# A change to a kernel

A Trainium2 kernel in Tile for eight cores. Each change is traced through the code before it is run; then its result is given, and at the end why.

## The inputs

From the reference program:

~~~python
kernel_name = 'mk_adaln_d1_jaxref_r8_ef8d47'
~~~

The reference program's inputs, by name, type and shape, before any split over the cores:

~~~text
L0_attn_x: bfloat16 [16, 256, 128]
L0_attn_inW_f: bfloat16 [512, 128]
L0_attn_convW_f: bfloat16 [256, 1, 4]
L0_attn_convB_f: bfloat16 [256]
L0_attn_xpW_f: bfloat16 [40, 256]
L0_attn_dtW_f: bfloat16 [256, 8]
L0_attn_dtB_f: bfloat16 [256]
L0_attn_Alog_f: bfloat16 [256, 16]
L0_attn_Dp_f: bfloat16 [256]
L0_attn_outW_f: bfloat16 [128, 256]
L0_attn_inW_b: bfloat16 [512, 128]
L0_attn_convW_b: bfloat16 [256, 1, 4]
L0_attn_convB_b: bfloat16 [256]
L0_attn_xpW_b: bfloat16 [40, 256]
L0_attn_dtW_b: bfloat16 [256, 8]
L0_attn_dtB_b: bfloat16 [256]
L0_attn_Alog_b: bfloat16 [256, 16]
L0_attn_Dp_b: bfloat16 [256]
L0_attn_outW_b: bfloat16 [128, 256]
L0_ffn_router_w: bfloat16 [8, 128]
L0_ffn_w1: bfloat16 [8, 128, 256]
L0_ffn_w2: bfloat16 [8, 256, 128]
L0_c: bfloat16 [16, 128]
L0_wmod: bfloat16 [128, 768]
~~~

## The kernel

This version passes the check below. Lines that stand in the diff are not repeated here, as marked.

~~~python
from concourse import mybir
import concourse.bass as bass
AF = mybir.ActivationFunctionType
ALU = mybir.AluOpType
# ... lines 5 to 11 stand in the diff
def kernel(tc, ins, outs):
    nc = tc.nc
    I = {k[3:]: v for k, v in ins.items()}
    out = outs[0]
    S = ("f", "b")
    W = lambda name, s: I[f"attn_{name}_{s}"]
    with tc.sbuf_pool(name="const", bufs=1) as cp, \
            tc.sbuf_pool(name="work", bufs=1) as wp, \
            tc.tile_pool(name="scratch", bufs=1, space=bass.MemoryType.DRAM) as dp, \
            tc.tile_pool(name="psum", bufs=2, space=bass.MemoryType.PSUM) as pp:
        def big(name):
            return pp.tile([128, 1024], F32, name=name, tag="big")
        def acc(name):
# ... lines 25 to 322 stand in the diff
                n = 0
                for i in range(2):
                    for c in range(2):
                        nc.tensor.matmul(ps[:, 128 * j:128 * j + 128],
# ... lines 327 to 333 stand in the diff
            mv2 = wp.tile([128, 2, 2], F32, name=f"mv2_{b}")
            for j in range(2):
                nc.vector.bn_stats(st2[:, j, :], x1[:, j, :])
                nc.vector.bn_aggr(mv2[:, j, :], st2[:, j, :])
            ve2 = wp.tile([128, 2], F32, name=f"ve2_{b}")
# ... lines 339 to 361 stand in the diff
            for j in range(2):
                nc.vector.max(mx[:, j, :], lg[:, j, :])
                nc.vector.max_index(ix[:, j, :], mx[:, j, :], lg[:, j, :])
            nc.vector.tensor_copy(ixf[:], ix[:, :, 0:2])
            dd = wp.tile([128, 2], F32, name=f"dd_{b}")
# ... lines 367 to 372 stand in the diff
            wf = wp.tile([128, 2, 2, 8], F32, name=f"wf_{b}")
            for j in range(2):
                for k in range(2):
                    nc.vector.tensor_scalar(wf[:, k, j, :], iota8[:], ixf[:, j, k:k + 1], ww[:, k, j:j + 1],
# ... lines 377 to 422 stand in the diff
~~~

## The check

Each version is built for the chip and then run in the instruction-level simulator with its race detector on. The run must end, and the outputs must be finite and agree with the reference within bounds. A version can fail by a data race, a semaphore race, a deadlock, NaN or inf, wrong values, a read of memory that it has not written, or a refusal by the build. The simulator fills memory that was never written with NaN and refuses most reads of bytes that still belong to an earlier tile. Tile gives a tile its slot at its first write; tiles of one tag take their slots in the order in which the code first writes them, while other ready work may be reordered; a deadlock over slots is found when the kernel is built.

## Change 1, to the kernel above

~~~diff
--- before.py
+++ after.py
@@ -5,7 +5,7 @@
 BF = mybir.dt.bfloat16
 F32 = mybir.dt.float32
 U32 = mybir.dt.uint32
-LAG = 4
+LAG = 5
 def input_shard_spec():
     ax = ("core_a", "core_b", "hbm")
     return {"L0_attn_x": (ax, None, None), "L0_c": (ax, None)}
@@ -25,298 +25,367 @@
             return pp.tile([128, 512], F32, name=name, tag="acc")
         def misc(name):
             return pp.tile([128, 512], F32, name=name, tag="misc")
+        def k1(shape, dt, name):
+            return wp.tile(shape, dt, name=name, tag="k1", bufs=14)
+        rowsA = cp.tile([6, 128], BF, name="rowsA")
+        rowsB = cp.tile([8, 128], BF, name="rowsB")
         x_sb = cp.tile([128, 4, 128], BF, name="x_sb")
-        for b in range(2):
-            nc.sync.dma_start(out=x_sb[:, 2 * b:2 * b + 2, :],
-                              in_=I["attn_x"][b, :, :].rearrange("(p j) d -> p j d", j=2))
-        rows = cp.tile([14, 128], BF, name="rows")
-        nc.scalar.dma_start(out=rows[12:14, :], in_=I["c"][:, :])
+        cw = cp.tile([128, 4, 4], BF, name="cw")
         wmod = cp.tile([128, 768], BF, name="wmod")
-        nc.scalar.dma_start(out=wmod[:], in_=I["wmod"][:, :])
-        cw = cp.tile([128, 4, 4], BF, name="cw")
-        inw = {}
-        for i, s in enumerate(S):
-            nc.scalar.dma_start(out=cw[:, 2 * i:2 * i + 2, :],
-                                in_=W("convW", s)[:, :, :].rearrange("(c p) o k -> p c (o k)", p=128))
-            inw[s] = cp.tile([128, 4, 128], BF, name=f"inw_{s}")
+        al = cp.tile([128, 4, 16], BF, name="al")
+        inw, xpn, dtn, own = {}, {}, {}, {}
+        for s in S:
+            inw[s] = k1([128, 4, 128], BF, f"inw_{s}")
+            xpn[s] = cp.tile([40, 256], BF, name=f"xpn_{s}")
+            dtn[s] = cp.tile([128, 2, 8], BF, name=f"dtn_{s}")
+            own[s] = cp.tile([128, 256], BF, name=f"own_{s}")
+        def ld_cw(eng, i):
+            eng.dma_start(out=cw[:, 2 * i:2 * i + 2, :],
+                          in_=W("convW", S[i])[:, :, :].rearrange("(c p) o k -> p c (o k)", p=128))
+        def ld_row(eng, t, r, ap):
+            eng.dma_start(out=t[r:r + 2, :], in_=ap.rearrange("(c p) -> c p", c=2))
+        def ld_inw(s):
             nc.sync.dma_start(out=inw[s][:], in_=W("inW", s)[:, :].rearrange("(c p) d -> p c d", p=128))
-        for i, s in enumerate(S):
-            for j, nm in enumerate(("convB", "dtB", "Dp")):
-                r = i * 6 + j * 2
-                nc.sync.dma_start(out=rows[r:r + 2, :], in_=W(nm, s)[:].rearrange("(c p) -> c p", c=2))
-        xpn, dtn, alog, own = {}, {}, {}, {}
-        al = cp.tile([128, 4, 16], BF, name="al")
-        for i, s in enumerate(S):
-            xpn[s] = cp.tile([40, 256], BF, name=f"xpn_{s}")
+        def ld_small(i):
+            s = S[i]
             nc.sync.dma_start(out=xpn[s][:], in_=W("xpW", s)[:, :])
-            dtn[s] = cp.tile([128, 2, 8], BF, name=f"dtn_{s}")
             nc.sync.dma_start(out=dtn[s][:], in_=W("dtW", s)[:, :].rearrange("(c p) r -> p c r", p=128))
-            nc.sync.dma_start(out=al[:, 2 * i:2 * i + 2, :],
-                              in_=W("Alog", s)[:, :].rearrange("(c p) n -> p c n", p=128))
+            nc.sync.dma_start(out=al[:, 2 * i:2 * i + 2, :], in_=W("Alog", s)[:, :].rearrange("(c p) n -> p c n", p=128))
+        nc.sync.dma_start(out=x_sb[:].rearrange("p (b j) d -> p b (j d)", b=2),
+                          in_=I["attn_x"][:, :, :].rearrange("b (p j) d -> p b (j d)", j=2))
+        ld_cw(nc.scalar, 0)
+        ld_inw("f")
+        nc.gpsimd.dma_start(out=rowsA[4:6, :], in_=I["c"][:, :])
+        nc.sync.dma_start(out=wmod[:], in_=I["wmod"][:, :])
+        ld_row(nc.gpsimd, rowsA, 0, W("convB", "f")[:])
+        ld_row(nc.gpsimd, rowsA, 2, W("dtB", "f")[:])
+        ld_small(0)
+        ld_cw(nc.sync, 1)
+        ld_inw("b")
+        ld_small(1)
+        for r, (nm, s) in enumerate((("convB", "b"), ("dtB", "b"), ("Dp", "f"), ("Dp", "b"))):
+            ld_row(nc.sync, rowsB, 2 * r, W(nm, s)[:])
         for s in S:
-            own[s] = cp.tile([128, 256], BF, name=f"own_{s}")
             nc.sync.dma_start(out=own[s][:], in_=W("outW", s)[:, :])
         rw = cp.tile([8, 128], BF, name="rw")
         nc.sync.dma_start(out=rw[:], in_=I["ffn_router_w"][:, :])
         w1 = cp.tile([128, 8, 256], BF, name="w1")
-        nc.sync.dma_start(out=w1[:], in_=I["ffn_w1"][:, :, :].rearrange("e d f -> d e f"))
-        w2 = cp.tile([128, 8, 2, 128], BF, name="w2")
-        for e in range(8):
-            nc.sync.dma_start(out=w2[:, e, :, :], in_=I["ffn_w2"][e, :, :].rearrange("(c p) d -> p c d", p=128))
+        w2 = cp.tile([128, 16, 128], BF, name="w2")
         ones = cp.tile([128, 128], F32, name="ones")
         nc.vector.memset(ones[:], 1.0)
-        ident = cp.tile([128, 128], BF, name="ident")
-        identf = cp.tile([128, 128], F32, name="identf")
-        nc.gpsimd.affine_select(ident[:], ones[:], pattern=[[1, 128]], compare_op=ALU.is_equal,
-                                fill=0.0, base=0, channel_multiplier=-1)
-        nc.gpsimd.affine_select(identf[:], ones[:], pattern=[[1, 128]], compare_op=ALU.is_equal,
-                                fill=0.0, base=0, channel_multiplier=-1)
-        iota8 = cp.tile([128, 8], F32, name="iota8")
-        nc.gpsimd.iota(iota8[:], pattern=[[1, 8]], base=0, channel_multiplier=0,
-                       allow_small_or_imprecise_dtypes=True)
-        nhalf = cp.tile([128, 4], F32, name="nhalf")
-        nc.vector.memset(nhalf[:], -0.5)
+        warm = wp.tile([128, 512], BF, name="warm", tag="h_", bufs=3)
+        nc.vector.memset(warm[:], 0.0)
         hpad = cp.tile([128, 2, 262], BF, name="hpad")
         nc.vector.memset(hpad[:, :, 0:3], 0.0)
         nc.vector.memset(hpad[:, :, 259:262], 0.0)
-        diagc = cp.tile([128, 4, 4, 128], BF, name="diagc", tag="p4", bufs=4)
-        for i in range(2):
-            nc.gpsimd.affine_select(diagc[:, 2 * i:2 * i + 2, :, :].rearrange("p a k e -> p (a k) e"),
+        nhalf = cp.tile([128, 4], F32, name="nhalf")
+        nc.vector.memset(nhalf[:], -0.5)
+        ident = cp.tile([128, 128], BF, name="ident")
+        identf = cp.tile([128, 128], F32, name="identf")
+        for t in (ident, identf):
+            nc.gpsimd.affine_select(t[:], ones[:], pattern=[[1, 128]], compare_op=ALU.is_equal,
+                                    fill=0.0, base=0, channel_multiplier=-1)
+        pw = big("ps_warm")
+        for _ in range(10):
+            nc.tensor.matmul(pw[:, 0:512], lhsT=warm[:, 0:128], rhs=warm[:], start=True, stop=True)
+        diagc = {}
+        def mk_diagc(i):
+            diagc[i] = wp.tile([128, 2, 4, 128], BF, name=f"diagc{i}", tag="k2", bufs=2)
+            nc.gpsimd.affine_select(diagc[i][:].rearrange("p a k e -> p (a k) e"),
                                     cw[:, 2 * i:2 * i + 2, :].rearrange("p a k -> p (a k)").unsqueeze(2).to_broadcast([128, 8, 128]),
                                     pattern=[[0, 8], [1, 128]], compare_op=ALU.is_equal,
                                     fill=0.0, base=0, channel_multiplier=-1)
-        wmodf = cp.tile([128, 768], F32, name="wmodf", tag="p4", bufs=4)
-        nc.vector.tensor_copy(wmodf[:], wmod[:])
+        mk_diagc(0)
+        st = wp.tile([128, 4, 6], F32, name="st")
+        mv = wp.tile([128, 4, 2], F32, name="mv")
+        ve = wp.tile([128, 4], F32, name="ve")
+        rstd = wp.tile([128, 4], F32, name="rstd")
+        for j in range(4):
+            nc.vector.bn_stats(st[:, j, :], x_sb[:, j, :])
+            nc.vector.bn_aggr(mv[:, j, :], st[:, j, :])
+        nc.vector.tensor_scalar_add(ve[:], mv[:, :, 1], 1e-5)
+        nc.gpsimd.tensor_tensor(rstd[:], ve[:], nhalf[:], ALU.pow)
+        A = cp.tile([128, 4, 16], F32, name="A")
+        def mk_A(i):
+            ea = wp.tile([128, 32], F32, name=f"ea{i}")
+            nc.scalar.activation(ea[:], al[:, 2 * i:2 * i + 2, :].rearrange("p a n -> p (a n)"), AF.Exp)
+            nc.vector.tensor_scalar_mul(A[:, 2 * i:2 * i + 2, :].rearrange("p a n -> p (a n)"), ea[:], -1.0)
+        vecA = cp.tile([128, 4], F32, name="vecA")
+        vecB = cp.tile([128, 8], F32, name="vecB")
+        csil = cp.tile([128, 2], F32, name="csil")
         ps = misc("ps_rows")
-        nc.tensor.matmul(ps[:, 0:14], lhsT=rows[:], rhs=ident[0:14, 0:14], start=True, stop=True)
-        vec = cp.tile([128, 12], F32, name="vec")
-        csil = cp.tile([128, 2], F32, name="csil")
-        nc.scalar.activation(csil[:], ps[:, 12:14], AF.Silu)
-        nc.vector.tensor_copy(vec[:], ps[:, 0:12])
-        convB = lambda i, c: vec[:, 6 * i + c:6 * i + c + 1]
-        dtB = lambda i, c: vec[:, 6 * i + 2 + c:6 * i + 3 + c]
-        Dp = lambda i, c: vec[:, 6 * i + 4 + c:6 * i + 5 + c]
+        nc.tensor.matmul(ps[:, 0:6], lhsT=rowsA[:], rhs=ident[0:6, 0:6], start=True, stop=True)
+        nc.scalar.activation(csil[:], ps[:, 4:6], AF.Silu)
+        nc.vector.tensor_copy(vecA[:], ps[:, 0:4])
+        convB = lambda i, c: vecA[:, c:c + 1] if i == 0 else vecB[:, c:c + 1]
+        dtB = lambda i, c: vecA[:, 2 + c:3 + c] if i == 0 else vecB[:, 2 + c:3 + c]
+        Dp = lambda i, c: vecB[:, 4 + 2 * i + c:5 + 2 * i + c]
+        cs3 = cp.tile([128, 3, 2], BF, name="cs3")
+        cr = wp.tile([128, 2, 2], F32, name="cr")
+        nc.vector.tensor_copy(cs3[:, 0, :], csil[:])
+        nc.vector.tensor_sub(cr[:, 0, :], csil[:], cs3[:, 0, :])
+        nc.vector.tensor_copy(cs3[:, 1, :], cr[:, 0, :])
+        nc.vector.tensor_sub(cr[:, 1, :], cr[:, 0, :], cs3[:, 1, :])
+        nc.vector.tensor_copy(cs3[:, 2, :], cr[:, 1, :])
         ps = misc("ps_mod")
         for j in range(6):
-            nc.tensor.matmul(ps[:, 2 * j:2 * j + 2], lhsT=wmodf[:, 128 * j:128 * j + 128], rhs=csil[:],
-                             start=True, stop=True)
+            for k in range(3):
+                nc.tensor.matmul(ps[:, 2 * j:2 * j + 2], lhsT=wmod[:, 128 * j:128 * j + 128], rhs=cs3[:, k, :],
+                                 start=(k == 0), stop=(k == 2))
         mod = cp.tile([128, 12], F32, name="mod")
         nc.vector.tensor_copy(mod[:], ps[:, 0:12])
         sc1 = cp.tile([128, 4], F32, name="sc1")
         nc.vector.tensor_scalar_add(sc1[:, 0:2], mod[:, 2:4], 1.0)
-        nc.vector.tensor_scalar_add(sc1[:, 2:4], mod[:, 8:10], 1.0)
         sa = lambda b: mod[:, b:b + 1]
         sb = lambda b: mod[:, 6 + b:7 + b]
-        gt = cp.tile([128, 3, 4], F32, name="gt")
-        gates = cp.tile([128, 4], F32, name="gates")
-        for i, col in enumerate((4, 10)):
-            g = mod[:, col:col + 2]
-            sl = slice(2 * i, 2 * i + 2)
-            nc.vector.tensor_scalar(gt[:, 0, sl], g, 0.0, 2.0, ALU.is_ge, ALU.mult)
-            nc.vector.tensor_scalar(gt[:, 0, sl], gt[:, 0, sl], -1.0, None, ALU.add)
-            nc.vector.tensor_mul(gt[:, 1, sl], g, gt[:, 0, sl])
-            nc.vector.tensor_scalar(gt[:, 1, sl], gt[:, 1, sl], 0.25, None, ALU.max)
-            nc.vector.tensor_mul(gates[:, sl], gt[:, 1, sl], gt[:, 0, sl])
-        st = wp.tile([128, 4, 6], F32, name="st")
-        mv = wp.tile([128, 4, 2], F32, name="mv")
-        for j in range(4):
-            nc.vector.bn_stats(st[:, j, :], x_sb[:, j, :])
-            nc.vector.bn_aggr(mv[:, j, :], st[:, j, :])
-        ve = wp.tile([128, 4], F32, name="ve")
-        rstd = wp.tile([128, 4], F32, name="rstd")
-        nc.vector.tensor_scalar_add(ve[:], mv[:, :, 1], 1e-5)
-        nc.gpsimd.tensor_tensor(rstd[:], ve[:], nhalf[:], ALU.pow)
-        xh = wp.tile([128, 4, 128], BF, name="xh")
-        for j in range(4):
-            nc.vector.tensor_scalar(xh[:, j, :], x_sb[:, j, :], mv[:, j, 0:1], rstd[:, j:j + 1],
-                                    ALU.subtract, ALU.mult)
-        ps = acc("ps_xT")
-        for j in range(4):
-            nc.tensor.matmul(ps[:, 128 * j:128 * j + 128], lhsT=xh[:, j, :], rhs=ident[:], start=True, stop=True)
-        for b in range(2):
-            nc.vector.tensor_scalar(hpad[:, b, 3:259].rearrange("p (t j) -> p j t", j=2),
-                                    ps[:, 256 * b:256 * b + 256].rearrange("p (j t) -> p j t", j=2),
-                                    sc1[:, b:b + 1], sa(b), ALU.mult, ALU.add)
         cxw, zw, xpT, dtT = {}, {}, {}, {}
-        for i, s in enumerate(S):
-            cxw[s] = cp.tile([128, 2, 4, 128], BF, name=f"cxw_{s}", tag="p4", bufs=4)
-            pb = big("ps_cx")
-            for c in range(2):
-                nc.tensor.matmul(pb[:, 512 * c:512 * c + 512], lhsT=inw[s][:, c, :],
-                                 rhs=diagc[:, 2 * i + c, :, :].rearrange("p k e -> p (k e)"), start=True, stop=True)
-            nc.scalar.copy(cxw[s][:, 0, :, :].rearrange("p k e -> p (k e)"), pb[:, 0:512])
-            nc.vector.tensor_copy(cxw[s][:, 1, :, :].rearrange("p k e -> p (k e)"), pb[:, 512:1024])
+        def prep_conv(i):
+            s = S[i]
+            cxw[s] = cp.tile([128, 2, 4, 128], BF, name=f"cxw_{s}")
+            for c in range(2):
+                ps = acc("ps_cx")
+                nc.tensor.matmul(ps[:], lhsT=inw[s][:, c, :], rhs=diagc[i][:, c, :, :].rearrange("p k e -> p (k e)"),
+                                 start=True, stop=True)
+                (nc.scalar.copy if c == 0 or i == 1 else nc.vector.tensor_copy)(
+                    cxw[s][:, c, :, :].rearrange("p k e -> p (k e)"), ps[:])
+        def prep_small(i):
+            s = S[i]
+            xpT[s] = cp.tile([128, 2, 48], BF, name=f"xpT_{s}")
+            dtT[s] = cp.tile([8, 256], BF, name=f"dtT_{s}")
+            nc.vector.memset(xpT[s][:, :, 24:32], 0.0)
+            ps = misc("ps_xp")
+            for c in range(2):
+                nc.tensor.matmul(ps[:, 40 * c:40 * c + 40], lhsT=xpn[s][:, 128 * c:128 * c + 128],
+                                 rhs=ident[0:40, 0:40], start=True, stop=True)
+            for c in range(2):
+                nc.tensor.matmul(ps[0:8, 128 + 128 * c:256 + 128 * c], lhsT=dtn[s][:, c, :], rhs=ident[:],
+                                 start=True, stop=True)
+            pv = ps[:, 0:80].rearrange("p (c e) -> p c e", c=2)
+            nc.scalar.copy(xpT[s][:, :, 0:24], pv[:, :, 0:24])
+            nc.scalar.copy(xpT[s][:, :, 32:48], pv[:, :, 24:40])
+            nc.scalar.copy(dtT[s][:], ps[0:8, 128:384])
+        def prep_z(s):
             zw[s] = cp.tile([128, 256], BF, name=f"zw_{s}")
             ps = misc("ps_zw")
             for c in range(2):
                 nc.tensor.matmul(ps[:, 128 * c:128 * c + 128], lhsT=inw[s][:, 2 + c, :], rhs=ident[:],
                                  start=True, stop=True)
             nc.scalar.copy(zw[s][:], ps[:, 0:256])
-            xpT[s] = cp.tile([128, 2, 40], BF, name=f"xpT_{s}")
-            dtT[s] = cp.tile([8, 256], BF, name=f"dtT_{s}")
-            ps = misc("ps_xp")
-            for c in range(2):
-                nc.tensor.matmul(ps[:, 40 * c:40 * c + 40], lhsT=xpn[s][:, 128 * c:128 * c + 128],
-                                 rhs=ident[0:40, 0:40], start=True, stop=True)
-            for c in range(2):
-                nc.tensor.matmul(ps[0:8, 128 + 128 * c:256 + 128 * c], lhsT=dtn[s][:, c, :], rhs=ident[:],
-                                 start=True, stop=True)
-            nc.vector.tensor_copy(xpT[s][:].rearrange("p c e -> p (c e)"), ps[:, 0:80])
-            nc.scalar.copy(dtT[s][:], ps[0:8, 128:384])
-        u, sz = {}, {}
-        for i, s in enumerate(S):
+        mk_A(0)
+        prep_conv(0)
+        prep_small(0)
+        def ln1(b):
+            xh = wp.tile([128, 2, 128], BF, name=f"xh{b}")
+            for j in range(2):
+                q = 2 * b + j
+                nc.vector.tensor_scalar(xh[:, j, :], x_sb[:, q, :], mv[:, q, 0:1], rstd[:, q:q + 1],
+                                        ALU.subtract, ALU.mult)
+            ps = misc("ps_xT")
+            for j in range(2):
+                nc.tensor.matmul(ps[:, 128 * j:128 * j + 128], lhsT=xh[:, j, :], rhs=ident[:], start=True, stop=True)
+            nc.vector.tensor_scalar(hpad[:, b, 3:259].rearrange("p (t j) -> p j t", j=2),
+                                    ps[:, 0:256].rearrange("p (j t) -> p j t", j=2),
+                                    sc1[:, b:b + 1], sa(b), ALU.mult, ALU.add)
+        u, sz, delta, duT, dtt, dB, cbc = {}, {}, {}, {}, {}, {}, {}
+        for s in S:
+            for c in range(2):
+                u[s, c] = cp.tile([128, 512], BF, name=f"u_{s}{c}")
+                delta[s, c] = cp.tile([128, 512], F32, name=f"delta_{s}{c}")
+                sz[s, c] = cp.tile([128, 512], BF, name=f"sz_{s}{c}")
+        def st_u(i, b):
+            s = S[i]
             for c in range(2):
                 ps = acc("ps_u")
                 for k in range(4):
                     o = k if s == "f" else 6 - k
-                    nc.tensor.matmul(ps[:], lhsT=cxw[s][:, c, k, :], rhs=hpad[:, :, o:o + 256],
+                    nc.tensor.matmul(ps[:, 0:256], lhsT=cxw[s][:, c, k, :], rhs=hpad[:, b, o:o + 256],
                                      start=(k == 0), stop=(k == 3))
-                u[s, c] = cp.tile([128, 512], BF, name=f"u_{s}{c}")
-                nc.scalar.activation(u[s, c][:], ps[:], AF.Silu, bias=convB(i, c))
-        Bt, dtt, cbc = {}, {}, {}
-        for i, s in enumerate(S):
-            ps = misc("ps_dt")
-            for c in range(2):
-                nc.tensor.matmul(ps[0:8, :], lhsT=xpT[s][:, c, 0:8], rhs=u[s, c][:], start=(c == 0), stop=(c == 1))
-            dtt[s] = cp.tile([8, 512], BF, name=f"dtt_{s}")
-            nc.vector.tensor_copy(dtt[s][:], ps[0:8, :])
+                nc.scalar.activation(u[s, c][:, 256 * b:256 * b + 256], ps[:, 0:256], AF.Silu, bias=convB(i, c))
+        def st_proj(i, b, split):
+            s = S[i]
+            ub = [u[s, c][:, 256 * b:256 * b + 256] for c in range(2)]
+            ps = misc("ps_dc")
+            for c in range(2):
+                nc.tensor.matmul(ps[0:48, 0:256], lhsT=xpT[s][:, c, :], rhs=ub[c], start=(c == 0), stop=(c == 1))
+            dtt[s, b] = cp.tile([8, 256], BF, name=f"dtt_{s}{b}")
+            nc.vector.tensor_copy(dtt[s, b][:], ps[0:8, 0:256])
+            ct = cp.tile([48, 256], BF, name=f"ct_{s}{b}")
+            nc.vector.tensor_copy(ct[32:48, :], ps[32:48, 0:256])
+            cd = dp.tile([16, 256], BF, name=f"cd_{s}{b}")
+            nc.sync.dma_start(out=cd[:], in_=ct[32:48, :])
+            cbc[s, b] = cp.tile([128, 16, 256], BF, name=f"cbc_{s}{b}", tag="cbc", bufs=3)
+            for g in range(split):
+                n = 16 // split
+                nc.sync.dma_start(out=cbc[s, b][:, n * g:n * g + n, :],
+                                  in_=cd[n * g:n * g + n, :].unsqueeze(0).to_broadcast([128, n, 256]))
             ps = misc("ps_B")
-            for tb in range(4):
+            for k in range(2):
                 for c in range(2):
-                    nc.tensor.matmul(ps[:, 16 * tb:16 * tb + 16], lhsT=u[s, c][:, 128 * tb:128 * tb + 128],
+                    nc.tensor.matmul(ps[:, 16 * k:16 * k + 16], lhsT=ub[c][:, 128 * k:128 * k + 128],
                                      rhs=xpT[s][:, c, 8:24], start=(c == 0), stop=(c == 1))
-            Bt[s] = cp.tile([128, 4, 16], BF, name=f"Bt_{s}")
-            nc.vector.tensor_copy(Bt[s][:].rearrange("p a n -> p (a n)"), ps[:, 0:64])
-            ps = acc("ps_C")
-            for c in range(2):
-                nc.tensor.matmul(ps[0:16, :], lhsT=xpT[s][:, c, 24:40], rhs=u[s, c][:], start=(c == 0), stop=(c == 1))
-            ct = cp.tile([16, 512], BF, name=f"ct_{s}")
-            nc.vector.tensor_copy(ct[:], ps[0:16, :])
-            cd = dp.tile([16, 512], BF, name=f"cd_{s}")
-            nc.sync.dma_start(out=cd[:], in_=ct[:])
-            for b in range(2):
-                cbc[s, b] = cp.tile([128, 16, 256], BF, name=f"cbc_{s}{b}", tag="cbc", bufs=3)
-                nc.sync.dma_start(out=cbc[s, b][:],
-                                  in_=cd[:, 256 * b:256 * b + 256].unsqueeze(0).to_broadcast([128, 16, 256]))
-        for i, s in enumerate(S):
-            for c in range(2):
-                ps = acc("ps_z")
+            Bt = cp.tile([128, 2, 16], BF, name=f"Bt_{s}{b}")
+            nc.vector.tensor_copy(Bt[:].rearrange("p a n -> p (a n)"), ps[:, 0:32])
+            for k in range(2):
+                dB[s, 2 * b + k] = cp.tile([128, 16, 128], BF, name=f"dB_{s}{2 * b + k}", tag="dB", bufs=6)
+            for g in range(split):
+                n = 16 // split
+                for k in range(2):
+                    nc.gpsimd.affine_select(dB[s, 2 * b + k][:, n * g:n * g + n, :],
+                                            Bt[:, k, n * g:n * g + n].unsqueeze(2).to_broadcast([128, n, 128]),
+                                            pattern=[[0, n], [1, 128]], compare_op=ALU.is_equal,
+                                            fill=0.0, base=0, channel_multiplier=-1)
+        def st_delta(i, b):
+            s = S[i]
+            for c in range(2):
+                ps = acc("ps_v")
+                nc.tensor.matmul(ps[:, 0:256], lhsT=dtT[s][:, 128 * c:128 * c + 128], rhs=dtt[s, b][:],
+                                 start=True, stop=True)
+                nc.scalar.activation(delta[s, c][:, 256 * b:256 * b + 256], ps[:, 0:256], AF.Softplus, bias=dtB(i, c))
+        def st_du(i, b, eng):
+            s = S[i]
+            duT[s, b] = cp.tile([128, 2, 256], BF, name=f"duT_{s}{b}")
+            du = []
+            for c in range(2):
+                d = wp.tile([128, 256], BF, name=f"du{c}", tag=f"du{c}", bufs=2)
+                eng.tensor_mul(d[:], delta[s, c][:, 256 * b:256 * b + 256], u[s, c][:, 256 * b:256 * b + 256])
+                du.append(d)
+            ps = misc("ps_duT")
+            for c in range(2):
+                for k in range(2):
+                    nc.tensor.matmul(ps[:, 256 * k + 128 * c:256 * k + 128 * c + 128],
+                                     lhsT=du[c][:, 128 * k:128 * k + 128], rhs=ident[:], start=True, stop=True)
+            nc.vector.tensor_copy(duT[s, b][:].rearrange("p a d -> p (a d)"), ps[:])
+        def st_z(s):
+            for c in range(2):
+                ps = misc("ps_z")
                 nc.tensor.matmul(ps[:], lhsT=zw[s][:, 128 * c:128 * c + 128], rhs=hpad[:, :, 3:259],
                                  start=True, stop=True)
-                sz[s, c] = cp.tile([128, 512], BF, name=f"sz_{s}{c}")
                 nc.scalar.activation(sz[s, c][:], ps[:], AF.Silu)
-        delta, duT = {}, {}
-        for i, s in enumerate(S):
-            for c in range(2):
-                ps = acc("ps_v")
-                nc.tensor.matmul(ps[:], lhsT=dtT[s][:, 128 * c:128 * c + 128], rhs=dtt[s][:], start=True, stop=True)
-                delta[s, c] = cp.tile([128, 512], F32, name=f"delta_{s}{c}")
-                nc.scalar.activation(delta[s, c][:], ps[:], AF.Softplus, bias=dtB(i, c))
-        for i, s in enumerate(S):
-            du = [None, None]
-            for c in range(2):
-                du[c] = cp.tile([128, 512], BF, name=f"du_{s}{c}")
-                nc.vector.tensor_mul(du[c][:], delta[s, c][:], u[s, c][:])
-            duT[s] = cp.tile([128, 4, 256], BF, name=f"duT_{s}")
-            for h in range(2):
-                ps = misc("ps_duT")
-                for k in range(2):
-                    tb = 2 * h + k
-                    for c in range(2):
-                        nc.tensor.matmul(ps[:, 256 * k + 128 * c:256 * k + 128 * c + 128],
-                                         lhsT=du[c][:, 128 * tb:128 * tb + 128], rhs=ident[:], start=True, stop=True)
-                nc.vector.tensor_copy(duT[s][:, 2 * h:2 * h + 2, :].rearrange("p a d -> p (a d)"), ps[:])
-        ea = cp.tile([128, 64], F32, name="ea")
-        nc.scalar.activation(ea[:], al[:].rearrange("p a n -> p (a n)"), AF.Exp)
-        A = cp.tile([128, 4, 16], F32, name="A")
-        nc.vector.tensor_scalar_mul(A[:].rearrange("p a n -> p (a n)"), ea[:], -1.0)
-        dB = {}
-        for s in S:
-            for b in range(2):
-                for k in range(2):
-                    tb = 2 * b + k
-                    dB[s, tb] = cp.tile([128, 16, 128], BF, name=f"dB_{s}{tb}", tag="dB", bufs=6)
-                    nc.gpsimd.affine_select(dB[s, tb][:], Bt[s][:, tb, :].unsqueeze(2).to_broadcast([128, 16, 128]),
-                                            pattern=[[0, 16], [1, 128]], compare_op=ALU.is_equal,
-                                            fill=0.0, base=0, channel_multiplier=-1)
-        dgD = cp.tile([128, 4, 128], BF, name="dgD")
-        for i in range(2):
-            for c in range(2):
-                nc.vector.tensor_scalar(dgD[:, 2 * i + c, :], ident[:], Dp(i, c), None, ALU.mult)
-        owT = cp.tile([128, 2, 2, 2, 128], BF, name="owT")
-        hga = cp.tile([128, 2], F32, name="hga")
-        nc.vector.tensor_scalar_mul(hga[:], gates[:, 0:2], 0.5)
         for b in range(2):
-            for i, s in enumerate(S):
-                ows = wp.tile([128, 256], BF, name=f"ows{b}{i}")
-                nc.vector.tensor_scalar(ows[:], own[s][:], hga[:, b:b + 1], None, ALU.mult)
-                ps = misc("ps_ow")
-                for c in range(2):
-                    nc.tensor.matmul(ps[:, 128 * c:128 * c + 128], lhsT=ows[:, 128 * c:128 * c + 128], rhs=ident[:],
-                                     start=True, stop=True)
-                nc.scalar.copy(owT[:, b, i, :, :].rearrange("p c o -> p (c o)"), ps[:, 0:256])
-        gbb = cp.tile([128, 2, 128], F32, name="gbb")
+            ln1(b)
+            st_u(0, b)
+            st_proj(0, b, 4 if b == 0 else 1)
         for b in range(2):
-            dg = wp.tile([128, 128], F32, name=f"dg{b}")
-            nc.vector.tensor_scalar(dg[:], identf[:], gates[:, 2 + b:3 + b], None, ALU.mult)
-            ps = misc("ps_gb")
-            nc.tensor.matmul(ps[:, 0:128], lhsT=ones[:], rhs=dg[:], start=True, stop=True)
-            nc.scalar.copy(gbb[:, b, :], ps[:, 0:128])
-        rT = cp.tile([128, 8], F32, name="rT")
-        ps = misc("ps_rT")
-        nc.tensor.matmul(ps[:, 0:8], lhsT=rw[:], rhs=ident[0:8, 0:8], start=True, stop=True)
-        nc.vector.tensor_copy(rT[:], ps[:, 0:8])
+            st_delta(0, b)
+            st_du(0, b, nc.vector)
         groups = [(i, c, g) for i in range(2) for c in range(2) for g in range(4)]
         dA, yps, yg = {}, {}, {}
-        order = []
-        for q in range(16 + LAG):
-            if q < 16:
-                order.append((q, 0))
-            if q >= LAG:
-                order.append((q - LAG, 1))
+        dgD = cp.tile([128, 4, 128], BF, name="dgD")
         cnt = [0]
+        def exps(q):
+            i, c, g = groups[q]
+            s = S[i]
+            t = wp.tile([128, 2, 4, 256], F32, name="dA", tag="dA", bufs=LAG + 2)
+            dA[q] = t
+            rc = 0 if s == "f" else 255
+            nc.vector.memset(t[:, :, :, rc:rc + 1], 0.0)
+            lo = 1 if s == "f" else 0
+            src = delta[s, c][:].rearrange("p (b t) -> p b t", b=2)
+            for bs in ((slice(0, 1), slice(1, 2)) if q == 0 else (slice(0, 2),)):
+                for k in range(4):
+                    nc.scalar.activation(t[:, bs, k, lo:lo + 255], src[:, bs, lo:lo + 255], AF.Exp,
+                                         scale=A[:, 2 * i + c, 4 * g + k:4 * g + k + 1])
         def scan_group(q, b):
             i, c, g = groups[q]
             s = S[i]
-            if b == 0:
-                t = wp.tile([128, 2, 4, 256], F32, name="dA", tag="dA", bufs=LAG + 2)
-                dA[q] = t
-                rc = 0 if s == "f" else 255
-                nc.vector.memset(t[:, :, :, rc:rc + 1], 0.0)
-                lo = 1 if s == "f" else 0
-                src = delta[s, c][:].rearrange("p (b t) -> p b t", b=2)
-                for k in range(4):
-                    nc.scalar.activation(t[:, :, k, lo:lo + 255], src[:, :, lo:lo + 255], AF.Exp,
-                                         scale=A[:, 2 * i + c, 4 * g + k:4 * g + k + 1])
             t = dA[q]
             pb = big("ps_dbu")
             pv = pb[:].rearrange("p (n t) -> p n t", n=4)
             for h in range(2):
                 for k in range(2):
-                    tb = 2 * b + k
                     nc.tensor.matmul(pv[:, 2 * h:2 * h + 2, 128 * k:128 * k + 128],
-                                     lhsT=duT[s][:, tb, 128 * c:128 * c + 128],
-                                     rhs=dB[s, tb][:, 4 * g + 2 * h:4 * g + 2 * h + 2, :], start=True, stop=True)
-            h_ = wp.tile([128, 1024], BF, name="h_", tag="h_", bufs=4)
+                                     lhsT=duT[s, b][:, k, 128 * c:128 * c + 128],
+                                     rhs=dB[s, 2 * b + k][:, 4 * g + 2 * h:4 * g + 2 * h + 2, :], start=True, stop=True)
+            h_ = wp.tile([128, 1024], BF, name="h_", tag="h_", bufs=3)
             a_ = t[:, b, :, :].rearrange("p n t -> p (n t)")
             if s == "f":
-                nc.vector.tensor_tensor_scan(h_[:], a_, pb[:], 0.0, ALU.mult, ALU.add)
+                nsp = 4 if (q, b) == (0, 0) else 1
+                for k in range(nsp):
+                    sl = slice(1024 // nsp * k, 1024 // nsp * (k + 1))
+                    nc.vector.tensor_tensor_scan(h_[:, sl], a_[:, sl], pb[:, sl], 0.0, ALU.mult, ALU.add)
             else:
                 nc.vector.tensor_tensor_scan(h_[:, ::-1], a_[:, ::-1], pb[:, ::-1], 0.0, ALU.mult, ALU.add)
             hc = wp.tile([128, 1024], BF, name="hc", tag="hc", bufs=4)
             cnt[0] += 1
-            eng = nc.vector if (cnt[0] % 5 == 0 or cnt[0] == 32) else nc.gpsimd
+            eng = nc.vector if (cnt[0] in (3, 6, 9, 12, 17, 22, 27, 31, 32)) else nc.gpsimd
             eng.tensor_mul(hc[:], h_[:], cbc[s, b][:, 4 * g:4 * g + 4, :].rearrange("p n t -> p (n t)"))
             if g == 0:
                 yps[b] = acc("ps_y")
-                nc.tensor.matmul(yps[b][:, 0:256], lhsT=dgD[:, 2 * i + c, :], rhs=u[s, c][:, 256 * b:256 * b + 256],
-                                 start=True, stop=False)
             for k in range(4):
                 nc.tensor.matmul(yps[b][:, 0:256], lhsT=ident[:], rhs=hc[:, 256 * k:256 * k + 256],
-                                 start=False, stop=(g == 3 and k == 3))
+                                 start=(g == 0 and k == 0), stop=False)
             if g == 3:
+                nc.tensor.matmul(yps[b][:, 0:256], lhsT=dgD[:, 2 * i + c, :], rhs=u[s, c][:, 256 * b:256 * b + 256],
+                                 start=False, stop=True)
                 yg[b, i, c] = wp.tile([128, 256], BF, name=f"yg{b}{i}{c}")
                 nc.vector.tensor_mul(yg[b, i, c][:], yps[b][:, 0:256], sz[s, c][:, 256 * b:256 * b + 256])
+        gates = cp.tile([128, 4], F32, name="gates")
+        owT = cp.tile([128, 2, 2, 2, 128], BF, name="owT")
+        gbb = cp.tile([128, 2, 128], F32, name="gbb")
+        rT = cp.tile([128, 8], F32, name="rT")
+        iota8 = cp.tile([128, 8], F32, name="iota8")
+        def bg_rows():
+            nc.sync.dma_start(out=w1[:], in_=I["ffn_w1"][:, :, :].rearrange("e d f -> d e f"))
+            nc.sync.dma_start(out=w2[:], in_=I["ffn_w2"][:, :, :].rearrange("e (c p) d -> p (e c) d", p=128))
+            ps = misc("ps_rowsB")
+            nc.tensor.matmul(ps[:, 0:8], lhsT=rowsB[:], rhs=ident[0:8, 0:8], start=True, stop=True)
+            nc.scalar.copy(vecB[:], ps[:, 0:8])
+            mk_diagc(1)
+            mk_A(1)
+        def bg_w():
+            prep_conv(1)
+            prep_z("f")
+            prep_z("b")
+            prep_small(1)
+        def bg_dgD():
+            for i in range(2):
+                for c in range(2):
+                    nc.vector.tensor_scalar(dgD[:, 2 * i + c, :], ident[:], Dp(i, c), None, ALU.mult)
+        def bg_u():
+            st_u(1, 0)
+            st_u(1, 1)
+            st_z("f")
+            st_z("b")
+        def bg_proj(b):
+            st_proj(1, b, 1)
+        def bg_delta():
+            for b in range(2):
+                st_delta(1, b)
+            for b in range(2):
+                st_du(1, b, nc.vector)
+        def bg_out():
+            nc.vector.tensor_scalar_add(sc1[:, 2:4], mod[:, 8:10], 1.0)
+            gt = wp.tile([128, 3, 4], F32, name="gt")
+            for i, col in enumerate((4, 10)):
+                g = mod[:, col:col + 2]
+                sl = slice(2 * i, 2 * i + 2)
+                nc.vector.tensor_scalar(gt[:, 0, sl], g, 0.0, 2.0, ALU.is_ge, ALU.mult)
+                nc.vector.tensor_scalar(gt[:, 0, sl], gt[:, 0, sl], -1.0, None, ALU.add)
+                nc.vector.tensor_mul(gt[:, 1, sl], g, gt[:, 0, sl])
+                nc.vector.tensor_scalar(gt[:, 1, sl], gt[:, 1, sl], 0.25, None, ALU.max)
+                nc.vector.tensor_mul(gates[:, sl], gt[:, 1, sl], gt[:, 0, sl])
+            hga = wp.tile([128, 2], F32, name="hga")
+            nc.vector.tensor_scalar_mul(hga[:], gates[:, 0:2], 0.5)
+            for b in range(2):
+                for i, s in enumerate(S):
+                    ows = wp.tile([128, 256], BF, name="ows", tag="ows", bufs=2)
+                    nc.vector.tensor_scalar(ows[:], own[s][:], hga[:, b:b + 1], None, ALU.mult)
+                    ps = misc("ps_ow")
+                    for c in range(2):
+                        nc.tensor.matmul(ps[:, 128 * c:128 * c + 128], lhsT=ows[:, 128 * c:128 * c + 128],
+                                         rhs=ident[:], start=True, stop=True)
+                    nc.scalar.copy(owT[:, b, i, :, :].rearrange("p c o -> p (c o)"), ps[:, 0:256])
+            for b in range(2):
+                dg = wp.tile([128, 128], F32, name="dg", tag="ows", bufs=2)
+                nc.vector.tensor_scalar(dg[:], identf[:], gates[:, 2 + b:3 + b], None, ALU.mult)
+                ps = misc("ps_gb")
+                nc.tensor.matmul(ps[:, 0:128], lhsT=ones[:], rhs=dg[:], start=True, stop=True)
+                nc.scalar.copy(gbb[:, b, :], ps[:, 0:128])
+            ps = misc("ps_rT")
+            nc.tensor.matmul(ps[:, 0:8], lhsT=rw[:], rhs=ident[0:8, 0:8], start=True, stop=True)
+            nc.scalar.copy(rT[:], ps[:, 0:8])
+            nc.gpsimd.iota(iota8[:], pattern=[[1, 8]], base=0, channel_multiplier=0,
+                           allow_small_or_imprecise_dtypes=True)
         def tail(b):
             ps = misc("ps_o")
             for j in range(2):
@@ -327,7 +396,7 @@
                                          lhsT=yg[b, i, c][:].rearrange("p (t j) -> p j t", j=2)[:, j, :],
                                          rhs=owT[:, b, i, c, :], start=(n == 0), stop=(n == 3))
                         n += 1
-            x1 = wp.tile([128, 2, 128], F32, name=f"x1_{b}")
+            x1 = k1([128, 2, 128], F32, f"x1_{b}")
             nc.vector.tensor_add(x1[:].rearrange("p j d -> p (j d)"), ps[:, 0:256],
                                  x_sb[:, 2 * b:2 * b + 2, :].rearrange("p j d -> p (j d)"))
             st2 = wp.tile([128, 2, 6], F32, name=f"st2_{b}")
@@ -339,23 +408,47 @@
             rs2 = wp.tile([128, 2], F32, name=f"rs2_{b}")
             nc.vector.tensor_scalar_add(ve2[:], mv2[:, :, 1], 1e-5)
             nc.gpsimd.tensor_tensor(rs2[:], ve2[:], nhalf[:, 0:2], ALU.pow)
-            xh2 = wp.tile([128, 2, 128], F32, name=f"xh2_{b}")
+            yield
+            xh2 = k1([128, 2, 128], F32, f"xh2_{b}")
             for j in range(2):
                 nc.vector.tensor_scalar(xh2[:, j, :], x1[:, j, :], mv2[:, j, 0:1], rs2[:, j:j + 1],
                                         ALU.subtract, ALU.mult)
             ps = misc("ps_hT")
             for j in range(2):
                 nc.tensor.transpose(ps[:, 128 * j:128 * j + 128], xh2[:, j, :], identf[:])
-            h2f = wp.tile([128, 256], F32, name=f"h2f_{b}")
+            h2f = k1([128, 256], F32, f"h2f_{b}")
             h2 = wp.tile([128, 256], BF, name=f"h2_{b}")
             nc.vector.tensor_scalar(h2[:], ps[:, 0:256], sc1[:, 2 + b:3 + b], sb(b), ALU.mult, ALU.add)
             nc.scalar.activation(h2f[:], ps[:, 0:256], AF.Identity, scale=sc1[:, 2 + b:3 + b], bias=sb(b))
+            yield
+            gl = {}
+            def e1(e):
+                ps = (misc, acc)[e % 2 if b == 1 else 0]("ps_e1")
+                for c in range(2):
+                    nc.tensor.matmul(ps[:, 256 * c:256 * c + 256], lhsT=w1[:, e, 128 * c:128 * c + 128], rhs=h2[:],
+                                     start=True, stop=True)
+                gl[e] = k1([128, 2, 256], BF, "gl")
+                nc.scalar.activation(gl[e][:].rearrange("p c t -> p (c t)"), ps[:], AF.Gelu)
+            oe = wp.tile([128, 2, 8, 128], BF, name=f"oe_{b}", tag="oe", bufs=1)
+            def e2(hf, j):
+                ps = (misc("ps_e2") if b == 0 else big("ps_e2"))
+                for e in range(4 * hf, 4 * hf + 4):
+                    for c in range(2):
+                        o = 128 * (e % 4)
+                        nc.tensor.matmul(ps[:, o:o + 128], lhsT=gl[e][:, c, 128 * j:128 * j + 128],
+                                         rhs=w2[:, 2 * e + c, :], start=(c == 0), stop=(c == 1))
+                nc.vector.tensor_mul(oe[:, j, 4 * hf:4 * hf + 4, :],
+                                     ps[:, 0:512].rearrange("p (e d) -> p e d", e=4),
+                                     we[:, j, 4 * hf:4 * hf + 4].unsqueeze(2).to_broadcast([128, 4, 128]))
             ps = misc("ps_r")
             for j in range(2):
                 nc.tensor.matmul(ps[:, 8 * j:8 * j + 8], lhsT=h2f[:, 128 * j:128 * j + 128], rhs=rT[:],
                                  start=True, stop=True)
             lg = wp.tile([128, 2, 8], F32, name=f"lg_{b}")
             nc.vector.tensor_copy(lg[:].rearrange("p j e -> p (j e)"), ps[:, 0:16])
+            e1(0)
+            e1(1)
+            yield
             mx = wp.tile([128, 2, 8], F32, name=f"mx_{b}")
             ix = wp.tile([128, 2, 8], U32, name=f"ix_{b}")
             ixf = wp.tile([128, 2, 2], F32, name=f"ixf_{b}")
@@ -367,6 +460,9 @@
             nc.vector.tensor_sub(dd[:], mx[:, :, 0], mx[:, :, 1])
             th = wp.tile([128, 2], F32, name=f"th_{b}")
             nc.scalar.activation(th[:], dd[:], AF.Tanh, scale=0.5)
+            e1(2)
+            e1(3)
+            yield
             ww = wp.tile([128, 2, 2], F32, name=f"ww_{b}")
             nc.vector.tensor_scalar(ww[:, 0, :], th[:], 0.5, 0.5, ALU.mult, ALU.add)
             nc.vector.tensor_scalar(ww[:, 1, :], th[:], -0.5, 0.5, ALU.mult, ALU.add)
@@ -377,46 +473,52 @@
                                             ALU.is_equal, ALU.mult)
             we = wp.tile([128, 2, 8], F32, name=f"we_{b}")
             nc.vector.tensor_add(we[:], wf[:, 0, :, :], wf[:, 1, :, :])
-            oe = cp.tile([128, 2, 8, 128], BF, name=f"oe_{b}", tag="p4", bufs=4)
-            for hf in range(2):
-                gl = {}
-                for e in range(4 * hf, 4 * hf + 4):
-                    ps = misc("ps_e1")
-                    for c in range(2):
-                        nc.tensor.matmul(ps[:, 256 * c:256 * c + 256], lhsT=w1[:, e, 128 * c:128 * c + 128], rhs=h2[:],
-                                         start=True, stop=True)
-                    gl[e] = wp.tile([128, 2, 256], BF, name="gl", tag="gl", bufs=6)
-                    nc.scalar.activation(gl[e][:].rearrange("p c t -> p (c t)"), ps[:], AF.Gelu)
-                pb = big("ps_e2")
-                for j in range(2):
-                    for e in range(4 * hf, 4 * hf + 4):
-                        for c in range(2):
-                            o = 512 * j + 128 * (e % 4)
-                            nc.tensor.matmul(pb[:, o:o + 128], lhsT=gl[e][:, c, 128 * j:128 * j + 128],
-                                             rhs=w2[:, e, c, :], start=(c == 0), stop=(c == 1))
-                for j in range(2):
-                    nc.vector.tensor_mul(oe[:, j, 4 * hf:4 * hf + 4, :],
-                                         pb[:, 512 * j:512 * j + 512].rearrange("p (e d) -> p e d", e=4),
-                                         we[:, j, 4 * hf:4 * hf + 4].unsqueeze(2).to_broadcast([128, 4, 128]))
+            e1(4)
+            e1(5)
+            e2(0, 0)
+            e2(0, 1)
+            yield
+            e1(6)
+            e1(7)
+            e2(1, 0)
+            e2(1, 1)
+            yield
             ps = misc("ps_f")
             for j in range(2):
                 for e in range(8):
                     nc.tensor.matmul(ps[:, 128 * j:128 * j + 128], lhsT=ident[:], rhs=oe[:, j, e, :],
                                      start=(e == 0), stop=(e == 7))
-            ft = wp.tile([128, 2, 128], F32, name=f"ft_{b}")
+            ft = k1([128, 2, 128], F32, f"ft_{b}")
             nc.vector.tensor_mul(ft[:], ps[:, 0:256].rearrange("p (j d) -> p j d", j=2),
                                  gbb[:, b, :].unsqueeze(1).to_broadcast([128, 2, 128]))
             mine = wp.tile([128, 256], BF, name=f"mine_{b}")
             nc.vector.tensor_add(mine[:], ft[:].rearrange("p j d -> p (j d)"), x1[:].rearrange("p j d -> p (j d)"))
-            every = cp.tile([128, 8, 256], BF, name=f"every{b}", tag="p4", bufs=4)
+            every = wp.tile([128, 8, 256], BF, name=f"every{b}", tag="every", bufs=1)
             with tc.collective(replica_groups=[list(range(8))], shared_outs=[every[:]], sems=1) as cc:
                 (recv,) = cc.sems
                 cc.remote_dma_broadcast_einops(every[:], mine[:], remote_sem=recv, repeat="R p f -> S p R f")
                 cc.wait_inc(recv, 16, acquire=[every[:]])
             nc.sync.dma_start(out=out[:, :, :].rearrange("(r b) (p j) d -> b p r (j d)", b=2, j=2)[b],
                               in_=every[:])
-        for q, b in order:
-            scan_group(q, b)
-            if (q, b) == (15, 0):
-                tail(0)
-        tail(1)
+            yield
+        bg = {0: bg_rows, 1: bg_w, 2: lambda: (bg_dgD(), bg_u()), 3: lambda: bg_proj(0), 4: lambda: (bg_proj(1), bg_delta()),
+              9: bg_out}
+        t0 = None
+        exps(0)
+        for q in range(16 + LAG):
+            if q + 1 < 16:
+                exps(q + 1)
+            if q < 16:
+                scan_group(q, 0)
+            if q >= LAG:
+                scan_group(q - LAG, 1)
+            if q in bg:
+                bg[q]()
+            if q == 15:
+                t0 = tail(0)
+            if t0 is not None:
+                next(t0, None)
+        for _ in t0:
+            pass
+        for _ in tail(1):
+            pass
~~~

### Trace

1. Hunks in diff order.
- `LAG = 4` to 5: tag `dA` holds 7 slots, and the b=1 scans trail by five groups.
- Loads: `rows` becomes `rowsA`/`rowsB`; `inw` moves to the new tag `k1` (14 slots); `diagc` to `k2` (2); `warm` shares `h_` (now 3).
- Setup is cut into `mk_A`, `prep_*`, `ln1`, and `st_*` per direction and batch half; C passes through `ct[32:48]`; `csil` is split into three bf16 parts.
- The scan loop: exps run one group ahead, the first scan is cut in four, the D term comes last, and `bg` work is interleaved.
- `tail` becomes a generator; its tiles use `k1`, `oe` (1 slot) and `every` (1 slot).

2. Row vectors. `rowsA` gets `convB f` at rows 0:2, `dtB f` at 2:4 and `c` at 4:6, and all six are written before `lhsT=rowsA[:]`. `vecA` takes columns 0:4 and `csil` takes 4:6. `rowsB` holds convB b, dtB b, Dp f, Dp b in pairs. `Dp(1,1)` is `vecB[:, 7:8]`, the second half of Dp b. `vecB` is written in `bg_rows` at q=0 and first read at q=2. The indices agree.

3. Three-part `csil`. Each residual subtracts the bf16 part just stored. The three products accumulate with `start=(k == 0)`, and one column pair closes before the next opens. The Trainium skill's PSUM page says `first_mm` clears a bank's bits and leaves the data, so closed columns survive. Precision is close to the former fp32 product.

4. Projection through 48 columns. `xpT` is written 0:24, 24:32 (memset) and 32:48, so no column is unwritten. The output is `ps[0:48, 0:256]`; `dtt` reads rows 0:8 and `ct[32:48]` reads rows 32:48, starting on a quadrant. The DMA to `cd` reads only `ct[32:48, :]`, so the unwritten rows 0:32 of `ct` are never touched. B uses columns 8:24, as before.

5. Scans. `memset(t[:, :, :, rc:rc + 1], 0.0)` puts a zero multiplier at t=0 of each n for "f". Cutting scan (0,0) into four 256-wide pieces with initial 0.0 therefore gives the same result. For "b" the zero is at t=255 and exps fill 0..254. At q=0, `exps(0)` writes both batch halves in separate activations. `yps` starts at g=0, k=0 and ends with the `dgD` matmul. `dgD` comes from q=2, before group 3 reads it. `sz` f is also made at q=2.

6. `dA` slots. In iteration q, `exps(q + 1)` runs while groups q-5..q are still needed: six tiles, plus the new one, is seven. At q=6, group 7 takes the slot of group 0, whose b=1 scan was at q=5. `LAG + 2` = 7 suffices.

7. Tag `acc` has two slots and `yps[0]`, `yps[1]` can hold both. Does background work starve? From q=0 only `yps[0]` is held. `prep_conv(1)` (q=1), `st_u` (q=2) and `st_delta` (q=4) take the other slot one after another, each freed by a copy or activation. `yps[1]` is first written at q=5 by `scan_group(0, 1)`, after the last `ps_v`. After that, `bg_out` and `tail(0)` use only `misc`; the `acc` uses in `e1` need `b == 1`. Every later `yps[0]` follows the end of its predecessor (q=3, 7, 11). No cycle.

8. Tags `dB` (6) and `cbc` (3). At q=4, `st_proj(1, 1)` first-writes the seventh and eighth `dB` and the fourth `cbc`, whose slots free only after `scan_group(7, 0)`. Would the gpsimd selects block the gpsimd `hc` products of groups 5..7? Only a fixed order would cause that; the stated rule keeps order within a tag and lets other ready work pass. The `hc` products are under tag `hc` and become ready without those selects. The `cbc` DMA may hold the sync queue, but groups 5..7 need no further sync DMA. `ps_dc` and `ps_B` are freed by copies, and `st_delta` needs `dtt`, not `dB`. The first readers of the late tiles come at `scan_group(8, 1)`, q=13. This closes.

9. PSUM space: `big` 2×2 banks, `acc` 2, `misc` 2: eight. `ps_warm` is written repeatedly by one engine and never read, so nothing stale reaches a result.

10. SBUF in bytes per partition, tiles rounded to 32. Const:
- Weights, inputs and small setup tiles through `sc1`: 16,640.
- `cxw` 4096, `xpT` 384, `dtT` 1024, `zw` 1024: 23,168.
- `u`, `delta`, `sz` 16,384; `dtt`, `ct` 4096: 43,648.
- `cbc` 24,576; `Bt` 256; `dB` 24,576; `duT` 4096: 97,152.
- `dgD`, `gates`, `owT`, `gbb`, `rT`, `iota8` 4192: 101,344.

Work:
- `k1` 14,336; `h_` 6144; `k2` 4096; `dA` 57,344; `hc` 8192; `du` 2048; `yg` 4096: 96,256.
- `oe` 4096; `every` 4096; `ows`, `xh`, `h2`, `mine` 4096: 108,544.
- Small statistics and router tiles 1920: 110,464.

The total is 211,808. The Trainium skill's SBUF page gives about 208 KiB usable, 212,992. It fits with about 1.2 KB to spare; a hidden reservation could upset it, and none is printed.

11. `k1` lifetimes. The first pass takes `inw` 2, `x1`, `xh2`, `h2f`, eight `gl` and `ft`: exactly 14, each 1024 bytes. `tail(1)` begins in the `inw` slots, last read at q=1, and all later reuse waits on `tail(0)` tiles that depend on nothing in `tail(1)`. `x1_0` is read last by `mine_0`, inside `tail(0)`.

12. The generator. Six `next` calls run at q=15..20, then the remainder is drained before `tail(1)`. `yg[0, ...]` is complete because `scan_group(15, 0)` precedes `t0 = tail(0)`. `e2` reads `we` through the closure only after the line `nc.vector.tensor_add(we[:], ...)`. `gl` 0..3 exist before `e2(0, ...)`, and 4..7 before `e2(1, ...)`. `w2[:, 2 * e + c, :]` matches the load `p (e c) d`, where e and c merge evenly.

13. `every` with one slot: can a peer's second broadcast overwrite `every0` before its output DMA has read it? The collective is given `shared_outs=[every[:]]`, and a collective's ready signals are what its peers wait for. The second tile takes its slot only when the `out` DMA of `every0` is done, so the signal follows. `oe` with one slot is likewise released by the `ps_f` matmuls of `tail(0)`.

14. Operands: gpsimd `hc`, `affine_select` and `iota` touch SBUF only; scans have a single PSUM input; matmul pairs agree in dtype (`wmod`/`cs3` bf16, `h2f`/`rT` fp32).

15. No fault survived. The riskiest points are the narrow SBUF margin and the single `every` slot. The latter is closed by `shared_outs=[every[:]]`; the slot cycles close by steps 6 to 8. The forecast is a pass.

Verdict before the run: it passes the check (chance of passing: 83 in 100).

### Result

The version passed the check.

## Why change 1 passed

A near version read memory that it had not written, or went out of bounds:

~~~text
concourse.bass_interp.WorkerFailure: Worker process crashed during simulation: 1 (exit code 1), 2 (exit code 1), 3 (exit code 1), 4 (exit code 1), 5 (exit code 1), 6 (exit code 1), 7 (exit code 1), 8 (exit code 1)
Worker 1 raised RuntimeError: Attempt to read data for sbuf tensor dgD_380 (id: 78) accessed memory that's uninitialized
(The other workers' errors are in this exception's `raised`, and on stderr.)
~~~

From that version to this one:

~~~diff
--- before.py
+++ after.py
@@ -502,5 +502,5 @@
                               in_=every[:])
             yield
-        bg = {0: bg_rows, 1: bg_w, 2: bg_u, 3: lambda: (bg_proj(0), bg_dgD()), 4: lambda: (bg_proj(1), bg_delta()),
+        bg = {0: bg_rows, 1: bg_w, 2: lambda: (bg_dgD(), bg_u()), 3: lambda: bg_proj(0), 4: lambda: (bg_proj(1), bg_delta()),
               9: bg_out}
         t0 = None
~~~

The change moves the D product from the start of each y accumulation to its end: in `scan_group`, `if g == 3:` now holds the matmul with `lhsT=dgD[:, 2 * i + c, :]`. The first group with g equal to 3 is q=3, through `scan_group(3, 0)`. In the main loop `bg[q]()` comes after the scans of the same trip, so work that group 3 needs must be traced by trip 2.

The line `2: lambda: (bg_dgD(), bg_u())` does that. `bg_dgD` in turn reads `Dp`, which is `vecB`, written in `bg_rows` at q=0.

The near version had `3: lambda: (bg_proj(0), bg_dgD())`. There the q=3 matmul comes in code order before any write of `dgD`, so no dependency can hold it for the later write. Its message names the tile, `dgD_380`, as read while uninitialized. The only lines that differ are the two `bg` entries, so the pair is the matmul of `scan_group(3, 0)` and the `tensor_scalar` writes in `bg_dgD`.

The rule comes from the code and the message: a reader depends only on writes traced before it. The kernel before the change filled `dgD` ahead of all scans.

On a chip. No chip run of this version is shown, and a pass in the simulator leaves that open.

The trace in hindsight. Step 5 decided it: "`dgD` comes from q=2, before group 3 reads it". It does not spell out that `bg[q]()` follows the scans in each trip, which makes q=2 the last possible trip; step 15 then names the SBUF margin and `every` as riskiest, not this order.

The sums of steps 6, 10 and 11 recount to the same values: seven `dA` tiles, 211,808 bytes, fourteen `k1` tiles. 

Step 8 rests on the stated reordering rule, step 10 on no hidden reservation, and step 13 on the collective's ready signals. The pass settles the build's slot and space doubts, and the `every` doubt for the simulated run only.

To carry over. When setup work is spread through a software-pipelined loop, find the first trip that reads each tile and check whether the setup call stands before or after that read within the trip. Do this again when a use moves inside an accumulation, as the `dgD` product did.
